# Selection matrix `gsel` sent as fp32 and cast to bf16 on the Vector engine; Wigner coefficients computed in plain floats on the host

A Trainium2 kernel in raw Bass, reviewed for correctness before it was run.

## The reference

~~~python
import numpy as np
import jax
import jax.numpy as jnp
def _softmax(x, axis=-1):
    return jax.nn.softmax(x, axis=axis)
def _gelu(x):
    return jax.nn.gelu(x, approximate=True)
def _silu(x):
    return jax.nn.silu(x)
def _sigmoid(x):
    return jax.nn.sigmoid(x)
def _layernorm(x, axis=-1, eps=1e-05):
    m = jnp.mean(x, axis=axis, keepdims=True)
    v = jnp.var(x, axis=axis, keepdims=True)
    return (x - m) / jnp.sqrt(v + eps)
def _scatter_add(tgt, idx, src, axis=0):
    return tgt.at[idx].add(src)
def _segment_sum(src, seg, n):
    return jax.ops.segment_sum(src, seg, n)
kernel_name = 'mk_gnn_resnorm_d1_gnn_r64_1645f7'
def setup_inputs(seed: int=0):
    np.random.seed(seed)
    _w = jnp.asarray
    def _rec_inputs():
        import jax
        import jax.numpy as jnp
        _gk = jax.random.key(seed)
        x = -0.0008691 + 1 * jax.random.normal(jax.random.fold_in(_gk, 1), (100000, 128), jnp.float32)
        src = jax.random.randint(jax.random.fold_in(_gk, 2), (50000,), 0, 100000, jnp.int32)
        dst = jax.random.randint(jax.random.fold_in(_gk, 3), (50000,), 0, 100000, jnp.int32)
        _o = jnp.argsort(dst, stable=True)
        src = src[_o]
        dst = dst[_o]
        edge_attr_9 = 0.000458729 + 1.00015 * jax.random.normal(jax.random.fold_in(_gk, 11), (50000, 9), jnp.float32)
        return (x, src, dst, edge_attr_9)
    x, src, dst, edge_attr_9 = _rec_inputs()
    def _L0_gnn_setup():
        import jax, jax.numpy as jnp
        import numpy as np
        from fractions import Fraction
        from math import factorial
        def _su2_cg_coeff(j1, m1, j2, m2, j3, m3):
            if m3 != m1 + m2:
                return 0.0
            vmin = int(max(-j1 + j2 + m3, -j1 + m1, 0))
            vmax = int(min(j2 + j3 + m1, j3 - j1 + j2, j3 + m3))
            f = lambda n: factorial(round(n))
            C = ((2.0 * j3 + 1.0) * Fraction(f(j3 + j1 - j2) * f(j3 - j1 + j2) * f(j1 + j2 - j3) * f(j3 + m3) * f(j3 - m3), f(j1 + j2 + j3 + 1) * f(j1 - m1) * f(j1 + m1) * f(j2 - m2) * f(j2 + m2))) ** 0.5
            S = 0
            for v in range(vmin, vmax + 1):
                S += (-1) ** (v + j2 + m2) * Fraction(f(j2 + j3 + m1 - v) * f(j1 - m1 + v), f(v) * f(j3 - j1 + j2 - v) * f(j3 + m3 - v) * f(v + j1 - j2 - m3))
            return float(C * S)
        def _change_basis_real_to_complex(l):
            q = np.zeros((2 * l + 1, 2 * l + 1), dtype=np.complex128)
            for m in range(-l, 0):
                q[l + m, l + abs(m)] = 1 / np.sqrt(2)
                q[l + m, l - abs(m)] = -1j / np.sqrt(2)
            q[l, l] = 1
            for m in range(1, l + 1):
                q[l + m, l + abs(m)] = (-1) ** m / np.sqrt(2)
                q[l + m, l - abs(m)] = 1j * (-1) ** m / np.sqrt(2)
            return (-1j) ** l * q
        def wigner_3j(l1, l2, l3):
            C = np.zeros((2 * l1 + 1, 2 * l2 + 1, 2 * l3 + 1))
            for m1 in range(-l1, l1 + 1):
                for m2 in range(-l2, l2 + 1):
                    m3 = m1 + m2
                    if abs(m3) <= l3:
                        C[l1 + m1, l2 + m2, l3 + m3] = _su2_cg_coeff(l1, m1, l2, m2, l3, m3)
            Q1 = _change_basis_real_to_complex(l1)
            Q2 = _change_basis_real_to_complex(l2)
            Q3 = _change_basis_real_to_complex(l3)
            Cc = np.einsum('ij,kl,mn,ikn->jlm', Q1, Q2, np.conj(Q3.T), C.astype(np.complex128))
            Cr = np.real(Cc)
            return Cr / np.linalg.norm(Cr)
        MUL = 32
        IRREPS_IN = [(MUL, 0, 1), (MUL, 1, -1)]
        IRREPS_SH = [(1, 0, 1), (1, 1, -1), (1, 2, 1)]
        IRREPS_OUT = [(MUL, 0, 1), (MUL, 1, -1)]
        NUM_NEIGHBORS = 10.0
        N_NODES, N_EDGES = (10000, 100000)
        def _dim(irreps):
            return sum((m * (2 * l + 1) for m, l, _ in irreps))
        def _slices(irreps):
            s, out = (0, [])
            for m, l, _ in irreps:
                d = m * (2 * l + 1)
                out.append((s, s + d))
                s += d
            return out
        def _instructions():
            ins = []
            for i1, (m1, l1, p1) in enumerate(IRREPS_IN):
                for i2, (m2, l2, p2) in enumerate(IRREPS_SH):
                    for io, (mo, lo, po) in enumerate(IRREPS_OUT):
                        if abs(l1 - l2) <= lo <= l1 + l2 and p1 * p2 == po:
                            ins.append((i1, i2, io))
            return ins
        _INSTR = _instructions()
        _SL_IN, _SL_SH, _SL_OUT = (_slices(IRREPS_IN), _slices(IRREPS_SH), _slices(IRREPS_OUT))
        _W3J = [jnp.asarray(wigner_3j(IRREPS_IN[i1][1], IRREPS_SH[i2][1], IRREPS_OUT[io][1]), dtype=jnp.float32) for i1, i2, io in _INSTR]
        _NORM = []
        for _i1, _i2, _io in _INSTR:
            _alpha = 2 * IRREPS_OUT[_io][1] + 1
            _x = sum((IRREPS_IN[j1][0] * IRREPS_SH[j2][0] for j1, j2, jo in _INSTR if jo == _io))
            _NORM.append(float(np.sqrt(_alpha / _x)))
        def _tensor_product(x1, x2, weights):
            E = x1.shape[0]
            out = jnp.zeros((E, _dim(IRREPS_OUT)), dtype=x1.dtype)
            for k, (i1, i2, io) in enumerate(_INSTR):
                m1, l1, _ = IRREPS_IN[i1]
                m2, l2, _ = IRREPS_SH[i2]
                mo, lo, _ = IRREPS_OUT[io]
                a, b = _SL_IN[i1]
                c, d = _SL_SH[i2]
                e, f = _SL_OUT[io]
                x1s = x1[:, a:b].reshape(E, m1, 2 * l1 + 1)
                x2s = x2[:, c:d].reshape(E, m2, 2 * l2 + 1)
                seg = jnp.einsum('uvw,ijk,eui,evj->ewk', weights[k], _W3J[k], x1s, x2s, optimize='optimal') * _NORM[k]
                out = out.at[:, e:f].add(seg.reshape(E, mo * (2 * lo + 1)))
            return out
        key = jax.random.key(seed)
        ks = jax.random.split(key, 8)
        x = jax.random.normal(ks[0], (N_NODES, _dim(IRREPS_IN)), dtype=jnp.float32)
        edge_index = jax.random.randint(ks[1], (2, N_EDGES), 0, N_NODES)
        edge_attr = jax.random.normal(ks[2], (N_EDGES, _dim(IRREPS_SH)), dtype=jnp.float32)
        ws = {f'w{k}': jax.random.normal(ks[3 + k], (MUL, 1, MUL), dtype=jnp.float32) for k in range(len(_INSTR))}
        return {'x': x, 'edge_index': edge_index, 'edge_attr': edge_attr, **ws}
    _L0_gnn_all = _L0_gnn_setup()
    _L0_gnn_in = {k: v for k, v in _L0_gnn_all.items() if k in ('w0', 'w1', 'w2', 'w3', 'w4')}
    del _L0_gnn_all
    return {'x': x, 'src': src, 'dst': dst, 'edge_attr_9': edge_attr_9, 'L0_gnn_w0': _L0_gnn_in['w0'], 'L0_gnn_w1': _L0_gnn_in['w1'], 'L0_gnn_w2': _L0_gnn_in['w2'], 'L0_gnn_w3': _L0_gnn_in['w3'], 'L0_gnn_w4': _L0_gnn_in['w4']}
def reference(x, src, dst, edge_attr_9, L0_gnn_w0, L0_gnn_w1, L0_gnn_w2, L0_gnn_w3, L0_gnn_w4):
    import jax
    import jax.numpy as jnp
    def _L0_gnn_ref(x, edge_index, edge_attr, w0, w1, w2, w3, w4):
        import jax, jax.numpy as jnp
        import numpy as np
        from fractions import Fraction
        from math import factorial
        def _su2_cg_coeff(j1, m1, j2, m2, j3, m3):
            if m3 != m1 + m2:
                return 0.0
            vmin = int(max(-j1 + j2 + m3, -j1 + m1, 0))
            vmax = int(min(j2 + j3 + m1, j3 - j1 + j2, j3 + m3))
            f = lambda n: factorial(round(n))
            C = ((2.0 * j3 + 1.0) * Fraction(f(j3 + j1 - j2) * f(j3 - j1 + j2) * f(j1 + j2 - j3) * f(j3 + m3) * f(j3 - m3), f(j1 + j2 + j3 + 1) * f(j1 - m1) * f(j1 + m1) * f(j2 - m2) * f(j2 + m2))) ** 0.5
            S = 0
            for v in range(vmin, vmax + 1):
                S += (-1) ** (v + j2 + m2) * Fraction(f(j2 + j3 + m1 - v) * f(j1 - m1 + v), f(v) * f(j3 - j1 + j2 - v) * f(j3 + m3 - v) * f(v + j1 - j2 - m3))
            return float(C * S)
        def _change_basis_real_to_complex(l):
            q = np.zeros((2 * l + 1, 2 * l + 1), dtype=np.complex128)
            for m in range(-l, 0):
                q[l + m, l + abs(m)] = 1 / np.sqrt(2)
                q[l + m, l - abs(m)] = -1j / np.sqrt(2)
            q[l, l] = 1
            for m in range(1, l + 1):
                q[l + m, l + abs(m)] = (-1) ** m / np.sqrt(2)
                q[l + m, l - abs(m)] = 1j * (-1) ** m / np.sqrt(2)
            return (-1j) ** l * q
        def wigner_3j(l1, l2, l3):
            C = np.zeros((2 * l1 + 1, 2 * l2 + 1, 2 * l3 + 1))
            for m1 in range(-l1, l1 + 1):
                for m2 in range(-l2, l2 + 1):
                    m3 = m1 + m2
                    if abs(m3) <= l3:
                        C[l1 + m1, l2 + m2, l3 + m3] = _su2_cg_coeff(l1, m1, l2, m2, l3, m3)
            Q1 = _change_basis_real_to_complex(l1)
            Q2 = _change_basis_real_to_complex(l2)
            Q3 = _change_basis_real_to_complex(l3)
            Cc = np.einsum('ij,kl,mn,ikn->jlm', Q1, Q2, np.conj(Q3.T), C.astype(np.complex128))
            Cr = np.real(Cc)
            return Cr / np.linalg.norm(Cr)
        MUL = 32
        IRREPS_IN = [(MUL, 0, 1), (MUL, 1, -1)]
        IRREPS_SH = [(1, 0, 1), (1, 1, -1), (1, 2, 1)]
        IRREPS_OUT = [(MUL, 0, 1), (MUL, 1, -1)]
        NUM_NEIGHBORS = 10.0
        N_NODES, N_EDGES = (10000, 100000)
        def _dim(irreps):
            return sum((m * (2 * l + 1) for m, l, _ in irreps))
        def _slices(irreps):
            s, out = (0, [])
            for m, l, _ in irreps:
                d = m * (2 * l + 1)
                out.append((s, s + d))
                s += d
            return out
        def _instructions():
            ins = []
            for i1, (m1, l1, p1) in enumerate(IRREPS_IN):
                for i2, (m2, l2, p2) in enumerate(IRREPS_SH):
                    for io, (mo, lo, po) in enumerate(IRREPS_OUT):
                        if abs(l1 - l2) <= lo <= l1 + l2 and p1 * p2 == po:
                            ins.append((i1, i2, io))
            return ins
        _INSTR = _instructions()
        _SL_IN, _SL_SH, _SL_OUT = (_slices(IRREPS_IN), _slices(IRREPS_SH), _slices(IRREPS_OUT))
        _W3J = [jnp.asarray(wigner_3j(IRREPS_IN[i1][1], IRREPS_SH[i2][1], IRREPS_OUT[io][1]), dtype=jnp.float32) for i1, i2, io in _INSTR]
        _NORM = []
        for _i1, _i2, _io in _INSTR:
            _alpha = 2 * IRREPS_OUT[_io][1] + 1
            _x = sum((IRREPS_IN[j1][0] * IRREPS_SH[j2][0] for j1, j2, jo in _INSTR if jo == _io))
            _NORM.append(float(np.sqrt(_alpha / _x)))
        def _tensor_product(x1, x2, weights):
            E = x1.shape[0]
            out = jnp.zeros((E, _dim(IRREPS_OUT)), dtype=x1.dtype)
            for k, (i1, i2, io) in enumerate(_INSTR):
                m1, l1, _ = IRREPS_IN[i1]
                m2, l2, _ = IRREPS_SH[i2]
                mo, lo, _ = IRREPS_OUT[io]
                a, b = _SL_IN[i1]
                c, d = _SL_SH[i2]
                e, f = _SL_OUT[io]
                x1s = x1[:, a:b].reshape(E, m1, 2 * l1 + 1)
                x2s = x2[:, c:d].reshape(E, m2, 2 * l2 + 1)
                seg = jnp.einsum('uvw,ijk,eui,evj->ewk', weights[k], _W3J[k], x1s, x2s, optimize='optimal') * _NORM[k]
                out = out.at[:, e:f].add(seg.reshape(E, mo * (2 * lo + 1)))
            return out
        i, j = (edge_index[0], edge_index[1])
        summand = _tensor_product(x[i], edge_attr, [w0, w1, w2, w3, w4])
        out = jax.ops.segment_sum(summand, j, num_segments=x.shape[0])
        return out / float(np.sqrt(NUM_NEIGHBORS))
    edge_index = jnp.stack([src, dst])
    x = _layernorm(x + _L0_gnn_ref(x, edge_index, edge_attr_9, L0_gnn_w0, L0_gnn_w1, L0_gnn_w2, L0_gnn_w3, L0_gnn_w4), axis=-1)
    return x
_drawn_inputs = setup_inputs
def setup_inputs(seed=0):
    import zlib
    import numpy as np
    out = dict(_drawn_inputs(seed))
    spreads = {}
    factors = {}
    for name, (base, spread) in spreads.items():
        noise = np.random.default_rng([zlib.crc32(name.encode()), seed]).standard_normal(out[name].shape)
        drawn = base * np.exp(spread * noise) if base else spread * noise
        out[name] = jnp.asarray(drawn.astype(out[name].dtype))
    for name, factor in factors.items():
        out[name] = (out[name] * factor).astype(out[name].dtype)
    return out
~~~

## The kernel before

This version passed the check below.

~~~python
import concourse.bass as bass
from concourse import mybir
from contextlib import ExitStack
FP32 = mybir.dt.float32
BF16 = mybir.dt.bfloat16
I32 = mybir.dt.int32
ALU = mybir.AluOpType
ACT = mybir.ActivationFunctionType
AXX = mybir.AxisListType.X
P = 128
N_NODES, N_EDGES = 100000, 50000
MUL = 32
QT = 4
QE = QT * P
NQ = 98
E_PAD = NQ * QE
E_FULL = N_EDGES // P
E_TAIL = N_EDGES - E_FULL * P
OT = 8
NO = 98
LAG = 4
ROW = P + 1
TERMS = 5
COEF = 10
PARTS = 3
AP_ROWS, AP_COLS = 100, 5000
DP, DC = 125, 400
HCH = 100
HB = 32
NO_NODE = 1 << 22
EPS = 1e-5
def need(eng, sem, value):
    if isinstance(value, int) and value <= 0:
        return
    eng.wait_ge(sem, value)
def fixed(eng, value):
    return value if isinstance(value, int) else eng.snap(value)
def count(eng, value):
    return value if isinstance(value, int) else eng.to_reg(value)
def turns(q0, off, per):
    return q0 * (per // 2) + per * (off // 2 + 1)
def build(nc, x, srcT, src_tail, dst, dstT, dst_tail, attrT, w0, w1, w2, w3, w4, cst, gsel, out, FORCE=0):
    ctx = ExitStack()
    with ctx:
        def sb(name, shape, dt=FP32):
            return ctx.enter_context(nc.sbuf_tensor(name, shape, dt))
        def ps(name, shape, dt=FP32):
            return ctx.enter_context(nc.psum_tensor(name, shape, dt))
        def sem(name):
            return ctx.enter_context(nc.semaphore(name))
        msg_d = nc.dram_tensor("msg_scratch", [E_PAD, ROW], FP32, kind="Internal").ap()
        harm_d = nc.dram_tensor("harm_scratch", [PARTS * COEF, N_EDGES], BF16, kind="Internal").ap()
        lo_d = nc.dram_tensor("lo_scratch", [1, HB * HB], I32, kind="Internal").ap()
        cst_sb = sb("cst_sb", [P, 2 * P + 5 * MUL + 1])
        ident = cst_sb[:, 0:P]
        perm = cst_sb[:, P:2 * P]
        w_scale = cst_sb[:, 2 * P:2 * P + 5 * MUL]
        a_scale = cst_sb[0:AP_ROWS, 2 * P + 5 * MUL:2 * P + 5 * MUL + 1]
        gsel_sb = sb("gsel_sb", [PARTS * COEF, TERMS * P], BF16)
        w_raw = sb("w_raw", [P, 5 * MUL])
        w_sb = sb("w_sb", [P, 5 * MUL])
        src_tab = sb("src_tab", [P, NQ * QT], I32)
        dst_tab = sb("dst_tab", [P, NQ * QT], I32)
        dstf_tab = sb("dstf_tab", [P, NQ * QT])
        node_base = sb("node_base", [P, NO * OT])
        iota_f = sb("iota_f", [P, P])
        eps_sb = sb("eps_sb", [P, 1])
        ones_sb = sb("ones_sb", [P, 1])
        ha = sb("ha", [AP_ROWS, AP_COLS])
        hp = [sb(f"hp{i}", [AP_ROWS, AP_COLS], BF16) for i in range(PARTS)]
        dh = sb("dh", [DP, DC + 1], I32)
        qi = sb("qi", [DP, 2, DC], I32)
        qb = sb("qb", [DP, 2, DC], BF16)
        iota_b = sb("iota_b", [P, HB], BF16)
        oh = sb("oh", [DP, 2, 2, HCH, HB], BF16)
        hist = sb("hist", [HB, HB])
        pre = sb("pre", [HB, 2, HB])
        rowsum = sb("rowsum", [HB, 1])
        roff = sb("roff", [HB, 1])
        upper = sb("upper", [HB, HB])
        lo_f = sb("lo_f", [HB, HB])
        lo_i = sb("lo_i", [HB, HB], I32)
        bound = sb("bound", [HB, HB])
        bad = sb("bad", [DP, DC])
        bad2 = sb("bad2", [HB, 2, HB])
        badc = sb("badc", [P, 2])
        flag = sb("flag", [1, 1], I32)
        lo_row = sb("lo_row", [1, HB * HB], I32)
        idx = sb("idx", [P, 2, QT], I32)
        xg = sb("xg", [P, 2, QT, P])
        ht = sb("ht", [PARTS * COEF, 2, QE], BF16)
        xts = sb("xts", [P, 2, QE])
        prod = sb("prod", [P, 2, TERMS, QE])
        mts = sb("mts", [P, QE])
        mrow = sb("mrow", [P, 2, QT, ROW])
        win = sb("win", [P, 2, OT, ROW])
        dloc = sb("dloc", [P, OT])
        mask = sb("mask", [P, OT, P])
        xn = sb("xn", [P, 2, OT, P])
        y = sb("y", [P, 2, OT, P])
        on = sb("on", [P, 2, OT, P])
        st = sb("st", [P, OT, 6])
        dif = sb("dif", [P, OT])
        m2 = sb("m2", [P, OT])
        msum = sb("msum", [P, 2, OT])
        sq = sb("sq", [P, OT])
        tot = sb("tot", [P, OT])
        std = sb("std", [P, OT])
        rstd = sb("rstd", [P, 2, OT])
        nmr = sb("nmr", [P, 2, OT])
        xt_ps = ps("xt_ps", [P, QE])
        c_ps = [ps(f"c_ps{i}", [P, QE]) for i in range(2)]
        mt_ps = ps("mt_ps", [P, QE])
        m_ps = ps("m_ps", [P, QE])
        agg_ps = ps("agg_ps", [P, OT, P])
        pro_ps = ps("pro_ps", [P, P])
        s_zero = sem("s_zero")
        s_cst = sem("s_cst")
        s_w = sem("s_w")
        s_wz = sem("s_wz")
        s_wsc = sem("s_wsc")
        s_tab = sem("s_tab")
        s_dstf = sem("s_dstf")
        s_iota = sem("s_iota")
        s_ha = sem("s_ha")
        s_hs = sem("s_hs")
        s_hc = sem("s_hc")
        s_hr = sem("s_hr")
        s_hw = sem("s_hw")
        s_dh = sem("s_dh")
        s_q = sem("s_q")
        s_oh = sem("s_oh")
        s_hist = sem("s_hist")
        s_pre = sem("s_pre")
        s_roff = sem("s_roff")
        s_bad = sem("s_bad")
        s_badp = sem("s_badp")
        s_flag = sem("s_flag")
        s_lod = sem("s_lod")
        s_idx = sem("s_idx")
        s_xg = [sem(f"s_xg{i}") for i in range(2)]
        s_ht = [sem(f"s_ht{i}") for i in range(2)]
        s_xt = sem("s_xt")
        s_xtc = sem("s_xtc")
        s_coef = sem("s_coef")
        s_prod = sem("s_prod")
        s_mt = sem("s_mt")
        s_mtc = sem("s_mtc")
        s_m = sem("s_m")
        s_mc = sem("s_mc")
        s_ms = [sem(f"s_ms{i}") for i in range(2)]
        s_win = [sem(f"s_win{i}") for i in range(2)]
        s_xn = [sem(f"s_xn{i}") for i in range(2)]
        s_dl = sem("s_dl")
        s_mask = sem("s_mask")
        s_agg = sem("s_agg")
        s_add = sem("s_add")
        s_st = sem("s_st")
        s_sm = sem("s_sm")
        s_sq = sem("s_sq")
        s_tot = sem("s_tot")
        s_std = sem("s_std")
        s_rs = sem("s_rs")
        s_nm = sem("s_nm")
        s_norm = sem("s_norm")
        s_out = [sem(f"s_out{i}") for i in range(2)]
        s_cpy = sem("s_cpy")
        s_gtri = sem("s_gtri")
        s_gy = sem("s_gy")
        s_gm = sem("s_gm")
        s_gi = sem("s_gi")
        s_gg = sem("s_gg")
        s_gt = sem("s_gt")
        s_ge = sem("s_ge")
        s_gl = sem("s_gl")
        s_gc = sem("s_gc")
        s_gx = sem("s_gx")
        s_ga = sem("s_ga")
        s_gs = sem("s_gs")
        s_gsc = sem("s_gsc")
        block = ctx.enter_context(nc.Block())
        def prologue_sp(sp):
            sp.dma_start(cst_sb[:, :], cst[:, :]).then_inc(s_cst, 16)
            sp.dma_start(gsel_sb[:, :], gsel[:, :]).then_inc(s_cst, 16)
            sp.dma_start(ha[0:90, :], attrT.rearrange("j (r c) -> (j r) c", c=AP_COLS)).then_inc(s_ha, 16)
            sp.dma_start(ha[90:100, :], attrT[6:7, :].rearrange("j (r c) -> (j r) c", c=AP_COLS)).then_inc(s_ha, 16)
            sp.wait_ge(s_zero, 1)
            sp.dma_start(dh[:, 0:DC], dst.rearrange("(p c) -> p c", c=DC)).then_inc(s_dh, 16)
            sp.dma_start(dh[0:DP - 1, DC:DC + 1], dst[DC:N_EDGES].rearrange("(p c) -> p c", c=DC)[:, 0:1], allow_slow_non_contiguous=True).then_inc(s_dh, 16)
            sp.dma_start(src_tab[:, 0:E_FULL], srcT[:, :]).then_inc(s_tab, 16)
            sp.dma_start(src_tab[0:E_TAIL, E_FULL:E_FULL + 1], src_tail[:, :]).then_inc(s_tab, 16)
            sp.dma_start(dst_tab[:, 0:E_FULL], dstT[:, :]).then_inc(s_tab, 16)
            sp.dma_start(dst_tab[0:E_TAIL, E_FULL:E_FULL + 1], dst_tail[:, :]).then_inc(s_tab, 16)
            sp.wait_ge(s_wz, 1)
            sp.dma_start(w_raw[0:MUL, 0:MUL], w0[:, 0, :]).then_inc(s_w, 16)
            sp.dma_start(w_raw[0:MUL, MUL:2 * MUL], w1[:, 0, :]).then_inc(s_w, 16)
            for i in range(3):
                sp.dma_start(w_raw[MUL + i:P:3, 0:MUL], w3[:, 0, :]).then_inc(s_w, 16)
                sp.dma_start(w_raw[MUL + i:P:3, MUL:2 * MUL], w4[:, 0, :]).then_inc(s_w, 16)
                sp.dma_start(w_raw[MUL + i:P:3, (2 + i) * MUL:(3 + i) * MUL], w2[:, 0, :]).then_inc(s_w, 16)
            for i in range(PARTS):
                sp.wait_ge(s_hc, i + 1)
                sp.dma_start(harm_d[i * COEF:(i + 1) * COEF, :].rearrange("j (r c) -> (j r) c", c=AP_COLS),
                             hp[i][:, :]).then_inc(s_hw, 16)
            sp.wait_ge(s_flag, 1)
            sp.dma_start(lo_d.rearrange("a (p c) -> (a p) c", c=HB), lo_i[:, :]).then_inc(s_lod, 16)
            sp.wait_ge(s_lod, 16)
            sp.dma_start(lo_row[:, :], lo_d[:, :]).then_inc(s_lod, 16)
            sp.wait_ge(s_lod, 32)
            sp.wait_ge(s_hw, 16 * PARTS)
        def prologue_pool(pool):
            g = nc.gpsimd
            g.iota(iota_f[:, :], pattern=[[1, P]], base=0, channel_multiplier=0, allow_small_or_imprecise_dtypes=True)
            g.iota(iota_b[:, :], pattern=[[1, HB]], base=0, channel_multiplier=0, allow_small_or_imprecise_dtypes=True)
            g.iota(node_base[:, :], pattern=[[P, NO * OT]], base=0, channel_multiplier=0,
                   allow_small_or_imprecise_dtypes=True)
            g.iota(bound[:, :], pattern=[[QE, HB // OT], [0, OT]], base=(LAG - 1) * QE - P,
                   channel_multiplier=QE * HB // OT, allow_small_or_imprecise_dtypes=True)
            g.memset(upper[:, :], 1.0).then_inc(s_iota, 1)
            pool.wait_ge(s_iota, 1)
            g.affine_select(out=upper[:, :], in_=upper[:, :], compare_op=ALU.is_gt, fill=0.0, base=0,
                            pattern=[[1, HB]], channel_multiplier=-1).then_inc(s_iota, 1)
            for i in range(PARTS - 1):
                pool.wait_ge(s_hc, i + 1)
                g.tensor_tensor(ha[:, :], ha[:, :], hp[i][:, :], ALU.subtract).then_inc(s_hr, 1)
        def prologue_act(act):
            act.wait_ge(s_hs, 1)
            nc.scalar.copy(hp[0][:, :], ha[:, :]).then_inc(s_hc, 1)
            for i in range(1, PARTS):
                act.wait_ge(s_hr, i)
                nc.scalar.copy(hp[i][:, :], ha[:, :]).then_inc(s_hc, 1)
        def prologue_dve(dve):
            v = nc.vector
            v.memset(src_tab[:, :], 0)
            v.memset(dst_tab[:, :], NO_NODE)
            v.memset(dh[:, :], NO_NODE).then_inc(s_zero, 1)
            v.memset(w_raw[:, :], 0.0).then_inc(s_wz, 1)
            v.memset(eps_sb[:, :], EPS)
            v.memset(ones_sb[:, :], 1.0)
            v.memset(badc[:, :], 0.0).then_inc(s_pre, 1)
            dve.wait_ge(s_cst, 32)
            dve.wait_ge(s_ha, 32)
            v.tensor_scalar(ha[:, :], ha[:, :], a_scale, None, ALU.mult).then_inc(s_hs, 1)
            dve.wait_ge(s_dh, 32)
            v.tensor_scalar(qi[:, 0, :], dh[:, 0:DC], 12, None, ALU.logical_shift_right)
            v.tensor_scalar(qi[:, 1, :], dh[:, 0:DC], 7, HB - 1, ALU.logical_shift_right,
                            ALU.bitwise_and).then_inc(s_q, 1)
            dve.wait_ge(s_q, 1)
            v.tensor_copy(qb[:, :, :], qi[:, :, :]).then_inc(s_q, 1)
            dve.wait_ge(s_iota, 2)
            dve.wait_ge(s_q, 2)
            for ch in range(DC // HCH):
                need(dve, s_hist, ch - 1)
                for d in range(2):
                    last = v.tensor_tensor(
                        oh[:, ch % 2, d, :, :],
                        iota_b[0:DP, :].unsqueeze(1).to_broadcast([DP, HCH, HB]),
                        qb[:, d, ch * HCH:(ch + 1) * HCH].unsqueeze(2).to_broadcast([DP, HCH, HB]), ALU.is_equal)
                last.then_inc(s_oh, 1)
            v.tensor_tensor(bad[:, :], dh[:, 0:DC], dh[:, 1:DC + 1], ALU.is_gt).then_inc(s_pre, 1)
            dve.wait_ge(s_tab, 64)
            v.tensor_copy(dstf_tab[:, :], dst_tab[:, :]).then_inc(s_dstf, 1)
            dve.wait_ge(s_w, 16 * 11)
            v.tensor_tensor(w_sb[:, :], w_raw[:, :], w_scale, ALU.mult).then_inc(s_wsc, 1)
            dve.wait_ge(s_pre, 2)
            v.tensor_reduce(badc[0:DP, 0:1], bad[:, :], AXX, ALU.add).then_inc(s_pre, 1)
            dve.wait_ge(s_hist, DC // HCH)
            v.tensor_copy(hist[:, :], pro_ps[0:HB, 0:HB])
            v.tensor_copy(pre[:, 0, :], pro_ps[0:HB, 0:HB])
            v.tensor_reduce(rowsum[:, :], pro_ps[0:HB, 0:HB], AXX, ALU.add).then_inc(s_pre, 1)
            dve.wait_ge(s_pre, 4)
            a, step, n = 0, 1, 4
            while step < HB:
                v.tensor_copy(pre[:, 1 - a, 0:step], pre[:, a, 0:step])
                v.tensor_tensor(pre[:, 1 - a, step:HB], pre[:, a, step:HB], pre[:, a, 0:HB - step],
                                ALU.add).then_inc(s_pre, 1)
                a, step, n = 1 - a, 2 * step, n + 1
                dve.wait_ge(s_pre, n)
            v.tensor_tensor(lo_f[:, :], pre[:, a, :], hist[:, :], ALU.subtract).then_inc(s_pre, 1)
            dve.wait_ge(s_roff, 1)
            v.tensor_copy(roff[:, :], pro_ps[0:HB, 64:65]).then_inc(s_pre, 1)
            dve.wait_ge(s_pre, n + 2)
            v.tensor_scalar(lo_f[:, :], lo_f[:, :], roff[:, 0:1], None, ALU.add).then_inc(s_pre, 1)
            dve.wait_ge(s_pre, n + 3)
            v.tensor_copy(lo_i[:, :], lo_f[:, :])
            v.tensor_scalar(bad2[:, 0, :], hist[:, :], float(P), None, ALU.is_gt)
            v.tensor_tensor(bad2[:, 1, :], lo_f[:, :], bound[:, :], ALU.is_gt).then_inc(s_pre, 1)
            dve.wait_ge(s_pre, n + 4)
            v.tensor_reduce(badc[0:HB, 1:2], bad2[:, :, :].rearrange("p a b -> p (a b)"), AXX,
                            ALU.add).then_inc(s_bad, 1)
            dve.wait_ge(s_badp, 1)
            v.tensor_scalar(flag[:, :], pro_ps[0:1, 96:97], float(FORCE), None, ALU.add).then_inc(s_flag, 1)
        def prologue_pe(pe):
            for ch in range(DC // HCH):
                pe.wait_ge(s_oh, ch + 1)
                for c in range(HCH):
                    last = nc.tensor.matmul(pro_ps[0:HB, 0:HB], oh[:, ch % 2, 0, c, :], oh[:, ch % 2, 1, c, :],
                                            start=(ch == 0 and c == 0), stop=(ch == DC // HCH - 1 and c == HCH - 1))
                last.then_inc(s_hist, 1)
            pe.wait_ge(s_pre, 4)
            nc.tensor.matmul(pro_ps[0:HB, 64:65], upper[:, :], rowsum[:, :], start=True, stop=True).then_inc(s_roff, 1)
            pe.wait_ge(s_bad, 1)
            nc.tensor.matmul(pro_ps[0:1, 96:97], badc[:, 0:1], ones_sb[:, :], start=True, stop=False)
            nc.tensor.matmul(pro_ps[0:1, 96:97], badc[:, 1:2], ones_sb[:, :], start=False, stop=True).then_inc(s_badp, 1)
        def exists(at, off, n):
            return 0 <= at + off < n
        def pool_gather(pool, q0, s):
            first = fixed(pool, (q0 + s) * QT)
            free, made = count(pool, q0 + s - 1), count(pool, q0 + s + 1)
            pool.wait_ge(s_tab, 64)
            need(pool, s_xt, free)
            nc.gpsimd.tensor_copy(idx[:, s, :], src_tab[:, bass.ds(first, QT)]).then_inc(s_idx, 1)
            pool.wait_ge(s_tab, 64)
            pool.wait_ge(s_idx, made)
            for t in range(QT):
                pool.indirect_dma_start(
                    out=xg[:, s, t, :], out_offset=None, in_=x[:, :],
                    in_offset=bass.IndirectOffsetOnAxis(ap=idx[:, s, t:t + 1], axis=0),
                    bounds_check=N_NODES - 1, oob_is_err=False).then_inc(s_xg[s], 16)
        def pe_masks(pe, o, so, tiles):
            for j in tiles:
                last = nc.tensor.matmul(agg_ps[:, j, :], mask[:, j, :], win[:, so, j, 0:P], start=True, stop=True)
            return last
        def pe_slot(pe, q0, s, at, nodes):
            q = q0 + s
            msg, node = exists(at, s, NQ), nodes and exists(at, s - LAG, NO)
            o = q - LAG
            if msg:
                pe.wait_ge(s_xg[s], turns(q0, s, 16 * QT))
                need(pe, s_xtc, q)
                for t in range(QT):
                    last = nc.tensor.transpose(xt_ps[:, t * P:(t + 1) * P], xg[:, s, t, :], ident)
                last.then_inc(s_xt, 1)
                pe.wait_ge(s_ht[s], turns(q0, s, 16))
            if node:
                pe.wait_ge(s_mask, o + 1)
                need(pe, s_add, o)
            for c in range(TERMS):
                if msg:
                    need(pe, s_prod, 5 * q + c - 1)
                    nc.tensor.matmul(c_ps[(5 * s + c) % 2][:, :], gsel_sb[:, c * P:(c + 1) * P], ht[:, s, :],
                                     start=True, stop=True).then_inc(s_coef, 1)
                if node and c >= 1:
                    last = pe_masks(pe, o, s, range(2 * c - 2, 2 * c))
                    if c == TERMS - 1:
                        last.then_inc(s_agg, 1)
            if msg:
                pe.wait_ge(s_prod, 5 * q + 5)
                need(pe, s_mtc, q)
                for c in range(4):
                    wc = w_sb[:, 0:MUL] if c == 0 else w_sb[:, MUL:2 * MUL]
                    nc.tensor.matmul(mt_ps[c * MUL:(c + 1) * MUL, :], wc, prod[:, s, c, :], start=True, stop=(c == 0),
                                     tile_position=(0, c * MUL))
                for c in range(1, 4):
                    last = nc.tensor.matmul(mt_ps[c * MUL:(c + 1) * MUL, :], w_sb[:, (1 + c) * MUL:(2 + c) * MUL],
                                            prod[:, s, 4, :], start=False, stop=True, tile_position=(0, c * MUL))
                last.then_inc(s_mt, 1)
                pe.wait_ge(s_mtc, q + 1)
                need(pe, s_mc, q)
                for t in range(QT):
                    last = nc.tensor.transpose(m_ps[:, t * P:(t + 1) * P], mts[:, t * P:(t + 1) * P], perm)
                last.then_inc(s_m, 1)
        def ln_stats(dve, yt, sl, R, n, np_=P):
            v = nc.vector
            for j in range(R):
                last = v.bn_stats(st[0:np_, j, :], yt[:, j, :])
            last.then_inc(s_st, 1)
            dve.wait_ge(s_st, n + 1)
            v.tensor_tensor(dif[0:np_, 0:R], st[0:np_, 0:R, 1], st[0:np_, 0:R, 4], ALU.subtract)
            v.tensor_tensor(m2[0:np_, 0:R], st[0:np_, 0:R, 2], st[0:np_, 0:R, 5], ALU.add)
            v.tensor_tensor(msum[0:np_, sl, 0:R], st[0:np_, 0:R, 1], st[0:np_, 0:R, 4], ALU.add).then_inc(s_sm, 1)
            dve.wait_ge(s_sm, n + 1)
            v.scalar_tensor_tensor(sq[0:np_, 0:R], dif[0:np_, 0:R], float(P // 4), dif[0:np_, 0:R], ALU.mult,
                                   ALU.mult).then_inc(s_sq, 1)
            dve.wait_ge(s_sq, n + 1)
            v.tensor_tensor(tot[0:np_, 0:R], m2[0:np_, 0:R], sq[0:np_, 0:R], ALU.add).then_inc(s_tot, 1)
        def ln_std(act, R, n, np_=P):
            act.wait_ge(s_tot, n + 1)
            nc.scalar.activation(std[0:np_, 0:R], tot[0:np_, 0:R], ACT.Sqrt, bias=eps_sb[0:np_, :],
                                 scale=1.0 / P).then_inc(s_std, 1)
        def ln_shift(dve, sl, R, n, np_=P):
            dve.wait_ge(s_std, n + 1)
            nc.vector.reciprocal(rstd[0:np_, sl, 0:R], std[0:np_, 0:R]).then_inc(s_rs, 1)
            dve.wait_ge(s_rs, n + 1)
            nc.vector.scalar_tensor_tensor(nmr[0:np_, sl, 0:R], msum[0:np_, sl, 0:R], -0.5, rstd[0:np_, sl, 0:R],
                                           ALU.mult, ALU.mult).then_inc(s_nm, 1)
        def ln_apply(ot, yt, sl, R, np_=P):
            for j in range(R):
                last = nc.scalar.activation(ot[:, j, :], yt[:, j, :], ACT.Identity, bias=nmr[0:np_, sl, j:j + 1],
                                            scale=rstd[0:np_, sl, j:j + 1])
            last.then_inc(s_norm, 1)
        def dve_slot(dve, q0, s, at, nodes):
            q = q0 + s
            o = q - LAG
            v = nc.vector
            for c in range(TERMS):
                if exists(at, s, NQ):
                    if c == 0:
                        dve.wait_ge(s_xtc, q + 1)
                        need(dve, s_mt, q - 1)
                    dve.wait_ge(s_coef, 5 * q + c + 1)
                    v.tensor_tensor(prod[:, s, c, :], xts[:, s, :], c_ps[(5 * s + c) % 2][:, :],
                                    ALU.mult).then_inc(s_prod, 1)
                if c == 0 and nodes and exists(at, s - LAG - 1, NO):
                    ln_shift(dve, 1 - s, OT, o - 1)
            if nodes and exists(at, s - LAG, NO):
                dve.wait_ge(s_xn[s], turns(q0, s - LAG, 16) + (16 if at + s - LAG == NO - 1 else 0))
                need(dve, s_norm, o - 1)
                dve.wait_ge(s_agg, o + 1)
                h = OT // 2
                v.tensor_tensor(y[:, s, 0:h, :], xn[:, s, 0:h, :], agg_ps[:, 0:h, :], ALU.add)
                v.tensor_tensor(y[:, s, h:OT, :], xn[:, s, h:OT, :], agg_ps[:, h:OT, :], ALU.add).then_inc(s_add, 1)
                dve.wait_ge(s_add, o + 1)
                ln_stats(dve, y[:, s, :, :], s, OT, o)
            if nodes and exists(at, s - LAG + 1, NO):
                need(dve, s_agg, o + 1)
                dve.wait_ge(s_win[1 - s], turns(q0, s - LAG + 1, 16 * OT))
                v.tensor_tensor(dloc[:, :], win[:, 1 - s, :, P], node_base[:, bass.ds((o + 1) * OT, OT)],
                                ALU.subtract).then_inc(s_dl, 1)
                dve.wait_ge(s_dl, o + 2)
                v.tensor_tensor(mask[:, :, :], iota_f[:, :].unsqueeze(1).to_broadcast([P, OT, P]),
                                dloc[:, :].unsqueeze(2).to_broadcast([P, OT, P]), ALU.is_equal).then_inc(s_mask, 1)
        def act_slot(act, q0, s, at, nodes):
            q = q0 + s
            o = q - LAG
            msg = exists(at, s, NQ)
            if msg:
                need(act, s_prod, 5 * (q - 1))
                act.wait_ge(s_xt, q + 1)
                nc.scalar.copy(xts[:, s, :], xt_ps[:, :]).then_inc(s_xtc, 1)
            if nodes and exists(at, s - LAG - 1, NO):
                need(act, s_out[1 - s], turns(q0, s - LAG - 3, 16))
                act.wait_ge(s_nm, o)
                ln_apply(on[:, 1 - s, :, :], y[:, 1 - s, :, :], 1 - s, OT)
            if msg:
                need(act, s_m, q)
                act.wait_ge(s_mt, q + 1)
                nc.scalar.copy(mts[:, :], mt_ps[:, :]).then_inc(s_mtc, 1)
                act.wait_ge(s_m, q + 1)
                need(act, s_ms[s], turns(q0, s - 2, 16))
                act.wait_ge(s_dstf, 1)
                nc.scalar.copy(mrow[:, s, :, P], dstf_tab[:, bass.ds(q * QT, QT)])
                nc.scalar.copy(mrow[:, s, :, 0:P], m_ps[:, :].rearrange("p (t f) -> p t f", f=P)).then_inc(s_mc, 1)
            if nodes and exists(at, s - LAG, NO):
                ln_std(act, OT, o)
        def oct_io(sp, o, last, dram, load, buf, done):
            def move(rows, tile):
                sp.dma_start(*((tile, rows) if load else (rows, tile))).then_inc(done, 16)
            if not last:
                move(dram[bass.ds(o, OT * P), :].rearrange("(j p) d -> p j d", p=P), buf[:, :, :])
                return
            first = (NO - 1) * OT * P
            full = (N_NODES - first) // P
            rest = N_NODES - first - full * P
            move(dram[first:first + full * P, :].rearrange("(j p) d -> p j d", p=P), buf[:, 0:full, :])
            move(dram[first + full * P:N_NODES, :], buf[0:rest, full, :])
        def sp_slot(sp, q0, s, at, nodes):
            q = q0 + s
            o = q - LAG
            if exists(at, s + 1, NQ):
                cols = fixed(sp, (q + 1) * QE)
                need(sp, s_coef, 5 * q)
                if at + s + 1 < NQ - 1:
                    sp.dma_start(ht[:, 1 - s, :], harm_d[:, bass.ds(cols, QE)]).then_inc(s_ht[1 - s], 16)
                else:
                    sp.dma_start(ht[:, 1 - s, 0:N_EDGES - cols], harm_d[:, cols:N_EDGES]).then_inc(s_ht[1 - s], 16)
            if nodes and exists(at, s - LAG + 1, NO):
                _, los = nc.values_load_multi_w_load_instructions(
                    lo_row[0:1, bass.ds((o + 1) * OT, OT)], engines=[mybir.EngineType.SP], min_val=0,
                    max_val=N_EDGES)
                rows = fixed(sp, (o + 1) * OT * P)
                stored = count(sp, turns(q0, s - 1, 16)) if exists(at, s - 1, NQ) else 16 * (NQ // 2)
                stored2 = count(sp, turns(q0, s - 2, 16)) if exists(at, s - 2, NQ) else 16 * (NQ // 2)
                used = count(sp, o)
                sp.wait_ge(s_ms[1 - s], stored)
                sp.wait_ge(s_ms[s], stored2)
                need(sp, s_agg, used)
                for j in range(OT):
                    sp.dma_start(win[:, 1 - s, j, :], msg_d[bass.ds(los[j], P), :]).then_inc(s_win[1 - s], 16)
                need(sp, s_add, used)
                oct_io(sp, rows, at + s - LAG + 1 == NO - 1, x, True, xn[:, 1 - s, :, :], s_xn[1 - s])
            if nodes and exists(at, s - LAG - 1, NO):
                rows = fixed(sp, (o - 1) * OT * P)
                sp.wait_ge(s_norm, o)
                oct_io(sp, rows, at + s - LAG - 1 == NO - 1, out, False, on[:, 1 - s, :, :], s_out[1 - s])
            if exists(at, s, NQ):
                rows = fixed(sp, q * QE)
                sp.wait_ge(s_mc, q + 1)
                sp.dma_start(msg_d[bass.ds(rows, QE), :].rearrange("(t p) d -> p t d", p=P),
                             mrow[:, s, :, :]).then_inc(s_ms[s], 16)
        def run(eng, slot, nodes):
            lead = LAG + 4
            for q0 in range(0, lead, 2):
                for s in range(2):
                    slot(eng, q0, s, q0, nodes)
            with eng.Fori(lead, NQ - 3, 2) as q0:
                for s in range(2):
                    slot(eng, q0, s, lead, nodes)
            for q0 in range(NQ - 2, NQ + (LAG + 2 if nodes else 0), 2):
                for s in range(2):
                    slot(eng, q0, s, q0, nodes)
        def run_pool(pool):
            for s in range(2):
                pool_gather(pool, 0, s)
            with pool.Fori(2, NQ - 1, 2) as q0:
                for s in range(2):
                    pool_gather(pool, q0, s)
        NT = E_PAD // P
        edge_m = win[:, 0, 0, 0:P]
        edge_d = win[:, 0, 0, P:P + 1]
        d_wide, same, earlier, below = (mask[:, i, :] for i in range(4))
        rows_y = xn[:, 0, 0, :]
        CP = 125
        def general_sp(sp):
            sp.dma_start(out.rearrange("(a b) d -> a (b d)", b=CP), x.rearrange("(a b) d -> a (b d)", b=CP)).then_inc(s_cpy, 16)
            sp.wait_ge(s_ms[0], 16 * (NQ // 2))
            sp.wait_ge(s_ms[1], 16 * (NQ // 2))
            def load(t, last):
                rows = fixed(sp, t * P)
                need(sp, s_gsc, last)
                sp.dma_start(win[:, 0, 0, :], msg_d[bass.ds(rows, P), :]).then_inc(s_gm, 16)
            load(0, 0)
            with sp.Fori(1, NT) as t:
                load(t, count(sp, t * 16))
            def normalise(o, is_last):
                rows, stored, n = fixed(sp, o * OT * P), count(sp, o * 16), count(sp, o + 1)
                need(sp, s_out[0], stored)
                oct_io(sp, rows, is_last, out, True, y[:, 0, :, :], s_xn[0])
                sp.wait_ge(s_norm, n)
                oct_io(sp, rows, is_last, out, False, on[:, 0, :, :], s_out[0])
            sp.wait_ge(s_gsc, 16 * NT)
            normalise(0, False)
            with sp.Fori(1, NO - 1) as o:
                normalise(o, False)
            normalise(NO - 1, True)
            sp.wait_ge(s_out[0], 16 * (NO + 1))
        def general_pool(pool):
            nc.gpsimd.memset(below, 1.0).then_inc(s_gtri, 1)
            pool.wait_ge(s_gtri, 1)
            nc.gpsimd.affine_select(out=below, in_=below, compare_op=ALU.is_gt, fill=0.0, base=0,
                                    pattern=[[-1, P]], channel_multiplier=1).then_inc(s_gtri, 1)
            pool.wait_ge(s_cpy, 16)
            with pool.Fori(0, NT) as t:
                n = count(pool, t + 1)
                pool.wait_ge(s_gy, 1)
                pool.wait_ge(s_gi, n)
                pool.indirect_dma_start(out=rows_y, out_offset=None, in_=out[:, :],
                                        in_offset=bass.IndirectOffsetOnAxis(ap=idx[:, 0, 0:1], axis=0),
                                        bounds_check=N_NODES - 1, oob_is_err=False).then_inc(s_gg, 16)
                pool.wait_ge(s_gy, 1)
                pool.wait_ge(s_gx, n)
                pool.wait_ge(s_gs, n)
                pool.indirect_dma_start(out=out[:, :], out_offset=bass.IndirectOffsetOnAxis(ap=idx[:, 1, 0:1], axis=0),
                                        in_=rows_y, in_offset=None,
                                        bounds_check=N_NODES - 1, oob_is_err=False).then_inc(s_gsc, 16)
                pool.wait_ge(s_gsc, t * 16 + 16)
        def general_pe(pe):
            with pe.Fori(0, NT) as t:
                pe.wait_ge(s_gi, t + 1)
                nc.tensor.transpose(pro_ps[:, :], d_wide, ident).then_inc(s_gt, 1)
                pe.wait_ge(s_ge, t + 1)
                nc.tensor.matmul(agg_ps[:, 0, :], same, edge_m, start=True, stop=True).then_inc(s_ga, 1)
        def general_dve(dve):
            v = nc.vector
            v.memset(rows_y, 0.0).then_inc(s_gy, 1)
            dve.wait_ge(s_gtri, 2)
            with dve.Fori(0, NT) as t:
                dve.wait_ge(s_gm, t * 16 + 16)
                v.tensor_copy(idx[:, 0, 0:1], edge_d)
                v.tensor_copy(d_wide, edge_d.to_broadcast([P, P])).then_inc(s_gi, 1)
                dve.wait_ge(s_gi, t + 1)
                dve.wait_ge(s_gt, t + 1)
                v.tensor_tensor(same, pro_ps[:, :], d_wide, ALU.is_equal).then_inc(s_ge, 1)
                dve.wait_ge(s_ge, t + 1)
                v.tensor_tensor(earlier, same, below, ALU.mult).then_inc(s_gl, 1)
                dve.wait_ge(s_gl, t + 1)
                v.tensor_reduce(dloc[:, 0:1], earlier, AXX, ALU.add).then_inc(s_gc, 1)
                dve.wait_ge(s_gc, t + 1)
                v.scalar_tensor_tensor(idx[:, 1, 0:1], dloc[:, 0:1], float(1 << 17), edge_d, ALU.mult,
                                       ALU.add).then_inc(s_gx, 1)
                dve.wait_ge(s_gg, t * 16 + 16)
                dve.wait_ge(s_ga, t + 1)
                v.tensor_tensor(rows_y, rows_y, agg_ps[:, 0, :], ALU.add).then_inc(s_gs, 1)
            with dve.Fori(0, NO - 1) as o:
                dve.wait_ge(s_xn[0], o * 16 + 16)
                ln_stats(dve, y[:, 0, :, :], 0, OT, o)
                ln_shift(dve, 0, OT, o)
            dve.wait_ge(s_xn[0], 16 * (NO + 1))
            ln_stats(dve, y[:, 0, :, :], 0, OT, NO - 1)
            ln_shift(dve, 0, OT, NO - 1)
        def general_act(act):
            with act.Fori(0, NO) as o:
                ln_std(act, OT, o)
                act.wait_ge(s_nm, o + 1)
                ln_apply(on[:, 0, :, :], y[:, 0, :, :], 0, OT)
        def ways(eng, fast, slow):
            eng.wait_ge(s_flag, 1)
            f = eng.value_load(flag[0:1, 0:1], min_val=0, max_val=1 << 20)
            with eng.If(f == 0):
                fast()
            with eng.Else():
                slow()
        @block.sync
        def _(sp):
            prologue_sp(sp)
            sp.dma_start(ht[:, 0, :], harm_d[:, 0:QE]).then_inc(s_ht[0], 16)
            def fast():
                run(sp, sp_slot, True)
                sp.wait_ge(s_out[0], 16 * (NO // 2))
                sp.wait_ge(s_out[1], 16 * (NO // 2) + 16)
            def slow():
                run(sp, sp_slot, False)
                general_sp(sp)
            ways(sp, fast, slow)
        @block.gpsimd
        def _(pool):
            prologue_pool(pool)
            def slow():
                run_pool(pool)
                general_pool(pool)
            ways(pool, lambda: run_pool(pool), slow)
        @block.scalar
        def _(act):
            prologue_act(act)
            def slow():
                run(act, act_slot, False)
                general_act(act)
            ways(act, lambda: run(act, act_slot, True), slow)
        @block.vector
        def _(dve):
            prologue_dve(dve)
            def slow():
                run(dve, dve_slot, False)
                general_dve(dve)
            ways(dve, lambda: run(dve, dve_slot, True), slow)
        @block.tensor
        def _(pe):
            prologue_pe(pe)
            pe.wait_ge(s_cst, 32)
            pe.wait_ge(s_wsc, 1)
            def slow():
                run(pe, pe_slot, False)
                general_pe(pe)
            ways(pe, lambda: run(pe, pe_slot, True), slow)
def wigner_3j(l1, l2, l3):
    import numpy as np
    from fractions import Fraction
    from math import factorial
    def coeff(j1, m1, j2, m2, j3, m3):
        if m3 != m1 + m2:
            return 0.0
        vmin = int(max(-j1 + j2 + m3, -j1 + m1, 0))
        vmax = int(min(j2 + j3 + m1, j3 - j1 + j2, j3 + m3))
        f = factorial
        c = ((2.0 * j3 + 1.0) * Fraction(f(j3 + j1 - j2) * f(j3 - j1 + j2) * f(j1 + j2 - j3) * f(j3 + m3) * f(j3 - m3),
                                         f(j1 + j2 + j3 + 1) * f(j1 - m1) * f(j1 + m1) * f(j2 - m2) * f(j2 + m2))) ** 0.5
        s = 0
        for v in range(vmin, vmax + 1):
            s += (-1) ** (v + j2 + m2) * Fraction(f(j2 + j3 + m1 - v) * f(j1 - m1 + v),
                                                  f(v) * f(j3 - j1 + j2 - v) * f(j3 + m3 - v) * f(v + j1 - j2 - m3))
        return float(c * s)
    def basis(l):
        q = np.zeros((2 * l + 1, 2 * l + 1), dtype=np.complex128)
        for m in range(-l, 0):
            q[l + m, l + abs(m)] = 1 / np.sqrt(2)
            q[l + m, l - abs(m)] = -1j / np.sqrt(2)
        q[l, l] = 1
        for m in range(1, l + 1):
            q[l + m, l + abs(m)] = (-1) ** m / np.sqrt(2)
            q[l + m, l - abs(m)] = 1j * (-1) ** m / np.sqrt(2)
        return (-1j) ** l * q
    c = np.zeros((2 * l1 + 1, 2 * l2 + 1, 2 * l3 + 1))
    for m1 in range(-l1, l1 + 1):
        for m2 in range(-l2, l2 + 1):
            if abs(m1 + m2) <= l3:
                c[l1 + m1, l2 + m2, l3 + m1 + m2] = coeff(l1, m1, l2, m2, l3, m1 + m2)
    cc = np.einsum("ij,kl,mn,ikn->jlm", basis(l1), basis(l2), np.conj(basis(l3).T), c.astype(np.complex128))
    cr = np.real(cc)
    return cr / np.linalg.norm(cr)
def constants():
    import numpy as np
    from ml_dtypes import bfloat16
    neighbors = 10.0
    norm = {0: np.sqrt(1 / (2 * MUL)) / np.sqrt(neighbors), 1: np.sqrt(3 / (3 * MUL)) / np.sqrt(neighbors)}
    w000, w011, w101, w110, w121 = (wigner_3j(*l) for l in ((0, 0, 0), (0, 1, 1), (1, 0, 1), (1, 1, 0), (1, 2, 1)))
    t = np.abs(w121[0, 0, :]).max() or np.abs(w121[0, 1, :]).max()
    w_scale = np.zeros((P, 5 * MUL))
    g = np.zeros((COEF, TERMS, P))
    V = [slice(MUL + i, P, 3) for i in range(3)]
    w_scale[:MUL, :MUL] = norm[0] * w000[0, 0, 0]
    g[0, 0, :MUL] = 1
    w_scale[MUL:, :MUL] = norm[0] * w110[0, 0, 0]
    w_scale[:MUL, MUL:2 * MUL] = norm[1] * w011[0, 0, 0]
    w_scale[MUL:, MUL:2 * MUL] = norm[1] * t
    w_scale[MUL:, 2 * MUL:] = norm[1] * w101[0, 0, 0]
    g[0, 4, MUL:] = 1
    for i in range(3):
        for j in range(3):
            g[1 + j, 0, V[i]] = w110[i, j, 0] / w110[0, 0, 0]
        for k in range(3):
            g[1 + i, 1 + k, :MUL] = w011[0, i, k] / w011[0, 0, 0]
            for j in range(5):
                row, by = (9, np.sqrt(3)) if j == 2 else (4 + j, 1)
                g[row, 1 + k, V[i]] = w121[i, j, k] / t * by
    whole = np.rint(g)
    assert np.abs(g - whole).max() < 1e-9 and np.abs(whole).max() <= 2
    gsel = np.tile(whole.reshape(COEF, TERMS * P), (PARTS, 1)).astype(bfloat16)
    ident = np.eye(P)
    perm = np.zeros((P, P))
    perm[np.arange(MUL), np.arange(MUL)] = 1
    for k in range(3):
        for w in range(MUL):
            perm[MUL + k * MUL + w, MUL + 3 * w + k] = 1
    a_scale = np.ones((P, 1))
    a_scale[90:AP_ROWS] = 1 / np.sqrt(3)
    cst = np.concatenate([ident, perm, w_scale, a_scale], axis=1).astype(np.float32)
    return cst, gsel
def host_layout(inputs):
    import numpy as np
    x, src, dst, attr = (np.asarray(inputs[n]) for n in ("x", "src", "dst", "edge_attr_9"))
    full = E_FULL * P
    cst, gsel = constants()
    arrays = {
        "x": x,
        "srcT": src[:full].reshape(E_FULL, P).T, "src_tail": src[full:].reshape(E_TAIL, 1),
        "dst": dst,
        "dstT": dst[:full].reshape(E_FULL, P).T, "dst_tail": dst[full:].reshape(E_TAIL, 1),
        "attrT": attr.T,
        **{f"w{i}": np.asarray(inputs[f"L0_gnn_w{i}"]) for i in range(5)},
        "cst": cst, "gsel": gsel,
    }
    return {n: np.ascontiguousarray(a) for n, a in arrays.items()}
def kernel(**inputs):
    import numpy as _np
    import concourse.bacc as _bacc
    from concourse import mybir as _mybir
    from concourse.bass_utils import run_bass_kernel_spmd as _run
    nc = _bacc.Bacc("TRN2", target_bir_lowering=False, num_devices=1)
    arrays = host_layout(inputs)
    args = [nc.dram_tensor(n, a.shape, _mybir.dt.from_np(a.dtype), kind="ExternalInput").ap()
            for n, a in arrays.items()]
    args.append(nc.dram_tensor("out", (N_NODES, P), _mybir.dt.float32, kind="ExternalOutput").ap())
    build(nc, *args)
    r = _run(nc, [arrays], core_ids=[0])
    return r.results[0]["out"]
~~~

## The change

The kernel's host side drops its dependence on `ml_dtypes` and `fractions`. The selection matrix goes to the chip as float32, lands in a new staging tensor `gsel_f`, and the Vector engine casts it once into the bf16 `gsel_sb` that the coefficient matmuls use. The Clebsch-Gordan coefficients are computed with ordinary float division. The entries of the matrix are whole numbers of magnitude at most 2, so the cast loses nothing, and the main pipeline stays as it was.

~~~diff
--- before.py
+++ after.py
@@ -55,8 +55,9 @@
         ident = cst_sb[:, 0:P]
         perm = cst_sb[:, P:2 * P]
         w_scale = cst_sb[:, 2 * P:2 * P + 5 * MUL]
         a_scale = cst_sb[0:AP_ROWS, 2 * P + 5 * MUL:2 * P + 5 * MUL + 1]
+        gsel_f = sb("gsel_f", [PARTS * COEF, TERMS * P])
         gsel_sb = sb("gsel_sb", [PARTS * COEF, TERMS * P], BF16)
         w_raw = sb("w_raw", [P, 5 * MUL])
         w_sb = sb("w_sb", [P, 5 * MUL])
         src_tab = sb("src_tab", [P, NQ * QT], I32)
@@ -180,9 +181,9 @@
         s_gsc = sem("s_gsc")
         block = ctx.enter_context(nc.Block())
         def prologue_sp(sp):
             sp.dma_start(cst_sb[:, :], cst[:, :]).then_inc(s_cst, 16)
-            sp.dma_start(gsel_sb[:, :], gsel[:, :]).then_inc(s_cst, 16)
+            sp.dma_start(gsel_f[:, :], gsel[:, :]).then_inc(s_cst, 16)
             sp.dma_start(ha[0:90, :], attrT.rearrange("j (r c) -> (j r) c", c=AP_COLS)).then_inc(s_ha, 16)
             sp.dma_start(ha[90:100, :], attrT[6:7, :].rearrange("j (r c) -> (j r) c", c=AP_COLS)).then_inc(s_ha, 16)
             sp.wait_ge(s_zero, 1)
             sp.dma_start(dh[:, 0:DC], dst.rearrange("(p c) -> p c", c=DC)).then_inc(s_dh, 16)
@@ -260,8 +261,9 @@
             v.tensor_tensor(bad[:, :], dh[:, 0:DC], dh[:, 1:DC + 1], ALU.is_gt).then_inc(s_pre, 1)
             dve.wait_ge(s_tab, 64)
             v.tensor_copy(dstf_tab[:, :], dst_tab[:, :]).then_inc(s_dstf, 1)
             dve.wait_ge(s_w, 16 * 11)
+            v.tensor_copy(gsel_sb[:, :], gsel_f[:, :])
             v.tensor_tensor(w_sb[:, :], w_raw[:, :], w_scale, ALU.mult).then_inc(s_wsc, 1)
             dve.wait_ge(s_pre, 2)
             v.tensor_reduce(badc[0:DP, 0:1], bad[:, :], AXX, ALU.add).then_inc(s_pre, 1)
             dve.wait_ge(s_hist, DC // HCH)
@@ -643,22 +645,21 @@
                 general_pe(pe)
             ways(pe, lambda: run(pe, pe_slot, True), slow)
 def wigner_3j(l1, l2, l3):
     import numpy as np
-    from fractions import Fraction
     from math import factorial
     def coeff(j1, m1, j2, m2, j3, m3):
         if m3 != m1 + m2:
             return 0.0
         vmin = int(max(-j1 + j2 + m3, -j1 + m1, 0))
         vmax = int(min(j2 + j3 + m1, j3 - j1 + j2, j3 + m3))
         f = factorial
-        c = ((2.0 * j3 + 1.0) * Fraction(f(j3 + j1 - j2) * f(j3 - j1 + j2) * f(j1 + j2 - j3) * f(j3 + m3) * f(j3 - m3),
-                                         f(j1 + j2 + j3 + 1) * f(j1 - m1) * f(j1 + m1) * f(j2 - m2) * f(j2 + m2))) ** 0.5
+        c = ((2.0 * j3 + 1.0) * (f(j3 + j1 - j2) * f(j3 - j1 + j2) * f(j1 + j2 - j3) * f(j3 + m3) * f(j3 - m3))
+             / (f(j1 + j2 + j3 + 1) * f(j1 - m1) * f(j1 + m1) * f(j2 - m2) * f(j2 + m2))) ** 0.5
         s = 0
         for v in range(vmin, vmax + 1):
-            s += (-1) ** (v + j2 + m2) * Fraction(f(j2 + j3 + m1 - v) * f(j1 - m1 + v),
-                                                  f(v) * f(j3 - j1 + j2 - v) * f(j3 + m3 - v) * f(v + j1 - j2 - m3))
+            s += ((-1) ** (v + j2 + m2) * (f(j2 + j3 + m1 - v) * f(j1 - m1 + v))
+                  / (f(v) * f(j3 - j1 + j2 - v) * f(j3 + m3 - v) * f(v + j1 - j2 - m3)))
         return float(c * s)
     def basis(l):
         q = np.zeros((2 * l + 1, 2 * l + 1), dtype=np.complex128)
         for m in range(-l, 0):
@@ -678,9 +679,8 @@
     cr = np.real(cc)
     return cr / np.linalg.norm(cr)
 def constants():
     import numpy as np
-    from ml_dtypes import bfloat16
     neighbors = 10.0
     norm = {0: np.sqrt(1 / (2 * MUL)) / np.sqrt(neighbors), 1: np.sqrt(3 / (3 * MUL)) / np.sqrt(neighbors)}
     w000, w011, w101, w110, w121 = (wigner_3j(*l) for l in ((0, 0, 0), (0, 1, 1), (1, 0, 1), (1, 1, 0), (1, 2, 1)))
     t = np.abs(w121[0, 0, :]).max() or np.abs(w121[0, 1, :]).max()
@@ -703,9 +703,9 @@
                 row, by = (9, np.sqrt(3)) if j == 2 else (4 + j, 1)
                 g[row, 1 + k, V[i]] = w121[i, j, k] / t * by
     whole = np.rint(g)
     assert np.abs(g - whole).max() < 1e-9 and np.abs(whole).max() <= 2
-    gsel = np.tile(whole.reshape(COEF, TERMS * P), (PARTS, 1)).astype(bfloat16)
+    gsel = np.tile(whole.reshape(COEF, TERMS * P), (PARTS, 1)).astype(np.float32)
     ident = np.eye(P)
     perm = np.zeros((P, P))
     perm[np.arange(MUL), np.arange(MUL)] = 1
     for k in range(3):
~~~

## The check

The check is the build for the chip, then a run in the instruction-level simulator with its race detector on. The run must end, and the outputs must be finite and agree with the reference within bounds. The ways it can end:

A. it passes
B. a data race: two accesses to the same memory (SBUF, PSUM or DRAM) that nothing orders, a PSUM bank conflict among them
C. a semaphore race: a wait that different increments can meet, or an increment or clear that is not ordered with a wait and can change what the wait sees
D. deadlock or hang: instructions wait on each other for ever, whether the build finds the cycle, the simulator stops, or the run times out
E. NaN or inf turns up in an output or on the way
F. wrong values: finite, but they differ from the reference by more than the check allows
G. a read of memory that was never written or still holds another tile's data, or an access out of bounds
H. the build refuses the kernel: no space, an operand or instruction that the hardware rules do not allow, or a check of the builder such as low-precision accumulation
I. the chip stops the program with an error

## The review, before the run

The device side changes in three places: a new SBUF tensor, a DMA with a new destination, and one extra Vector copy. The host side changes the coefficient arithmetic and one dtype.

**`gsel_f`, DMA write against Vector read.** The writer is `sp.dma_start(gsel_f[:, :], gsel[:, :]).then_inc(s_cst, 16)`. `s_cst` has exactly two increments of 16, from `cst_sb` and `gsel_f`. `prologue_dve` waits `dve.wait_ge(s_cst, 32)` before its `ha` scaling, well ahead of the new copy. A value of 32 needs both DMAs complete, so the read is ordered. The DMA fills all 30 x 640 elements and the copy reads the same extent, so no unwritten byte is read. `gsel_f` is written once and never reused.

**`gsel_sb`, Vector write against PE read.** This is the place that deserves the least trust, because `v.tensor_copy(gsel_sb[:, :], gsel_f[:, :])` carries no increment of its own. The next Vector instruction is `v.tensor_tensor(w_sb[:, :], w_raw[:, :], w_scale, ALU.mult).then_inc(s_wsc, 1)`. PE runs `pe.wait_ge(s_cst, 32)` and `pe.wait_ge(s_wsc, 1)` before `ways`, hence before any matmul that reads `gsel_sb` on either branch.

The question is whether a later Vector instruction's increment covers an earlier one. The passing version already relies on this across engines. In the `oh` loop only the second `tensor_tensor` increments `s_oh`, yet PE reads both halves after `pe.wait_ge(s_oh, ch + 1)`. Likewise `src_tab` is cleared without an increment, and SP overwrites it after `s_zero`. The new copy has the same form. `prologue_pe` never touches `gsel_sb`.

**Vector hazards.** The `w_sb` product reads `w_raw` and `w_scale`, neither written by the copy, so no same-engine read-after-write is introduced. The copy has one tensor input and starts at partition 0.

**Semaphore counts and progress.** No wait value changes. `s_cst` still ends at 32 and `s_wsc` at 1. The copy adds no wait, so no cycle can arise.

**Space.** `gsel_f` adds 640 x 4 = 2560 bytes per partition. The large items are `ha` 20000, three `hp` 30000, `oh` 25600, `prod` 20480, `xn`/`y`/`on` 24576, `win` 8256, and `xg`, `xts`, `mask`, `lo_row`, `mrow` about 4.1 KB each. All tensors together come to roughly 178.5 KB, about 174 KiB. The Trainium skill's SBUF page gives about 208 KiB usable on trn2, so the tensor fits. Every later tensor shifts by a multiple of 32 bytes, so alignment holds. PSUM is untouched.

**Dtypes.** The host array is now `np.float32`, so the DRAM tensor and `gsel_f` agree and the HWDGE DMA does no cast. An fp32 to bf16 Vector copy is legal; int32 to bf16 is already done for `qb`. The matmul still sees bf16 `gsel_sb` against bf16 `ht`.

**Numerics.** The entries are 0, ±1, ±2, exact in bf16. In `coeff` the parentheses keep the square root over the whole ratio, and the sign factor has a non-negative integer exponent since `j2 + m2 >= 0`. Factorial arguments are the same integers as before. The factorials are tiny, so float division is good to about 1e-16, against the assertion's `< 1e-9`.

An exact zero turning into noise would matter only for `t = ... or ...`. `w121[0, 0, :]` couples y with xy to give x and is truly nonzero, so the first operand is taken as before. Off-diagonal noise in `g` is removed by `np.rint`. `w_scale` moves by rounding only. No use of `Fraction` or `bfloat16` remains on the host.

**Unchanged code.** The slot pipeline, the window loads, the layer norm and the general branch are those of the version that passed.

Chances: A 95%, B 2%, C 0.5%, D 0.5%, E 0.3%, F 0.7%, G 0.3%, H 0.5%, I 0.2%.

Forecast: A

## The result

The version passed the check.

## Which parts matter

Each of these was run through the same check:

- the change without its part at lines 184 to 184 (from `sp.dma_start(gsel_sb[:, :], gsel[:, :]).then_inc(s_cst, 16)`) of the kernel before: was refused by the build ("ValueError: only gpsimd can initiate dmas that cast (dtypes that differ, or float32r to float32r), but attempted to cast in_=AP(tensor=DRamTensorHandle(name='gsel', shape=VecI64([30, 640]), dtype=dt.float32, base_partition=0, manual_sbuf_range=None, manual_base_name=None, donated_from=None), offset=0, ap=[[640, 30], [1, 640]], const_val=None, runtime_checks=(), dep_tracking_offset=None) to out=AP(tensor=SBTensorHandle(name='gsel_sb', shape=VecI64([30, 640]), dtype=dt.bfloat16, base_partition=0, manual_sbuf_range=None, manual_base_name=None, donated_from=")
- the change without its part at lines 264 to 264 (from `v.tensor_tensor(w_sb[:, :], w_raw[:, :], w_scale, ALU.mult).then_inc(s`) of the kernel before: read memory that it had not written, or went out of bounds ("RuntimeError: Attempt to read data for sbuf tensor gsel_sb (id: 8) accessed memory that's uninitialized")

## Why

The version passed. Two runs with a part left out show that, with the rest of the change in place, the new DMA destination and the new copy are both needed.

**The DMA's destination.** `gsel` is now float32 on the host, so `sp.dma_start(gsel_f[:, :], gsel[:, :]).then_inc(s_cst, 16)` moves float32 to float32. With the old destination `gsel_sb` kept and the rest of the change in place, the build refused: "only gpsimd can initiate dmas that cast". That agrees with the Trainium skill, page "DMA: Bandwidth & Descriptors", which gives casting to the GpSimd path alone.

**The writer of `gsel_sb`.** After the change the only writer is `v.tensor_copy(gsel_sb[:, :], gsel_f[:, :])`. With that line left out, the simulator stopped: "Attempt to read data for sbuf tensor gsel_sb (id: 8) accessed memory that's uninitialized". The DMA now fills a different tensor, so waits that still count correctly cannot make up for the missing copy.

**DMA before copy.** `s_cst` receives 16 from each of two DMAs. `dve.wait_ge(s_cst, 32)` stands earlier in `prologue_dve`, before the `ha` scaling, so the copy starts only when both have landed. A copy placed with the memsets above that wait would have read `gsel_f` before anything ordered it. A wait for 16 would not do either, since the same skill page says an intermediate value does not tell which bytes have landed. Neither slip was run.

**Copy before matmul.** The copy has no increment. The next Vector instruction does: `v.tensor_tensor(w_sb[:, :], w_raw[:, :], w_scale, ALU.mult).then_inc(s_wsc, 1)`. PE takes `pe.wait_ge(s_wsc, 1)` before `ways`, and the first read of `gsel_sb` is inside the slots. The race detector accepted this.

A second order exists. `ways` begins with `eng.wait_ge(s_flag, 1)`, and `s_flag` is raised by the last Vector instruction of the prologue, well after the copy. Even a copy placed after the `w_sb` product, but still in the prologue before the flag, should be covered. That variant was not run, so the runs do not separate the two orders.

PE's own `pe.wait_ge(s_cst, 32)`, which ordered the reads in the version before, no longer concerns `gsel_sb`. It covers only `cst_sb` and the staging tensor.

**Space.** `gsel_f` adds 640 x 4 = 2560 bytes per partition, to about 178 KB in all. The build accepted it.

**Numbers.** The entries are whole and at most 2 in magnitude. That is guarded by `assert np.abs(g - whole).max() < 1e-9 and np.abs(whole).max() <= 2`. Such values are exact in bf16, so the copy yields the matrix that was formerly sent directly.

Plain float division moves the coefficients by rounding only. `np.rint` removes that from `g`, and `w_scale` keeps only the rounding. The square root still covers the whole ratio, because the new parentheses close around the division before `** 0.5`.

The passing run covers the float arithmetic as a whole. The host edits were not run separately from the device edits. Nothing shown says whether the branch taken when the flag is nonzero was executed.

## On a chip

No run on a chip is shown, so speed and the chip's own timing of the copy remain open. The Trainium skill, page "VectorE: DVE Perf Modes", reports stale tails when the next Vector instruction reads what the last one wrote with no semaphore; here, by the code, the reader is PE and it waits for `s_flag`, raised many Vector instructions later.

## The review in hindsight

The forecast was right. The deciding step was to treat the copy's missing increment as the main suspicion and close it: the next Vector instruction raises `s_wsc`, PE waits for it before `ways`, and `prologue_pe` never touches `gsel_sb`. The precedent from the passing version, `s_oh` covering both halves of `oh`, is real and checkable in the code.

The review also saw the fact behind the first left-out-part run: it noted that the DMA does no cast because both sides are float32. It noted too that the copy reads the full extent that the DMA writes; the second run concerns `gsel_sb` rather than that extent.

One gap remains. It rested the PE order on `s_wsc` alone and called that the place deserving least trust. The line `eng.wait_ge(s_flag, 1)` in `ways` gives a second, later order from the same engine. Naming it would have strengthened the argument, though it too is an increment on a later Vector instruction and so rests on the same point as the precedent.

## What to carry to other kernels

When a tensor's dtype changes on the host, follow it to the DMA: a sync-queue DMA whose two sides differ in dtype is refused, so the cast must happen elsewhere: here in a Vector copy from a staging tensor, or else in a DMA issued from GpSimd. Once a staging tensor stands between, the load's semaphore no longer guards the final tensor but the staging one. Find the new writer, and check which increment the readers wait for and whether it orders that writer. A reader whose counts are all met can still read bytes that nobody wrote.
